# A change to a kernel

A Trainium2 kernel in raw Bass for eight cores. Each change is traced through the code before it is run; then its result is given, and at the end why.

## The inputs

From the reference program:

~~~python
kernel_name = 'mk_prb_d1_jaxref_2048_04d058'
def setup_inputs(seed: int = 0):
    np.random.seed(seed)
    _w = jnp.asarray
    def _L0_attn_setup():
        import jax, jax.numpy as jnp
        import numpy as np
        B, T, HID = (1, 2048, 2048)
        H = 16
        D = HID // H
        EPS = 1e-05
        def _layer_norm(x, eps=1e-05):
            mu = jnp.mean(x, axis=-1, keepdims=True)
            var = jnp.mean((x - mu) ** 2, axis=-1, keepdims=True)
            return (x - mu) * jax.lax.rsqrt(var + eps)
        def _feature_map(x, gamma, beta):
            return _layer_norm(x * gamma + beta)
        key = jax.random.key(seed)
        ks = jax.random.split(key, 8)
        s = HID ** (-0.5)
        return {'hidden_states': jax.random.normal(ks[0], (B, T, HID), jnp.float32), 'Wq': jax.random.normal(ks[1], (HID, HID), jnp.float32) * s, 'Wk': jax.random.normal(ks[2], (HID, HID), jnp.float32) * s, 'Wv': jax.random.normal(ks[3], (HID, HID), jnp.float32) * s, 'Wo': jax.random.normal(ks[4], (HID, HID), jnp.float32) * s, 'gamma': 1.0 + 0.1 * jax.random.normal(ks[5], (D,), jnp.float32), 'beta': 0.1 * jax.random.normal(ks[6], (D,), jnp.float32)}
    _L0_attn_in = _L0_attn_setup()
    def _L0_ffn_setup():
        import jax, jax.numpy as jnp
        import numpy as np
        HIDDEN = 2048
        INTER = 5632
        EPS = 1e-05
        def rms_norm(x, g):
            var = jnp.mean(x * x, axis=-1, keepdims=True)
            return x * jax.lax.rsqrt(var + EPS) * g
        def activation_quant(x):
            scale = 127.0 / jnp.clip(jnp.max(jnp.abs(x), axis=-1, keepdims=True), 1e-05, None)
            return jnp.clip(jnp.round(x * scale), -128, 127) / scale
        def weight_quant(w):
            scale = 1.0 / jnp.clip(jnp.mean(jnp.abs(w)), 1e-05, None)
            return jnp.clip(jnp.round(w * scale), -1, 1) / scale
        def ste(x, q):
            return x + jax.lax.stop_gradient(q - x)
        def bit_linear(x, w, g):
            xn = rms_norm(x, g)
            xq = ste(xn, activation_quant(xn))
            wq = ste(w, weight_quant(w))
            return xq @ wq.T
        key = jax.random.key(seed)
        k1, k2, k3 = jax.random.split(key, 3)
        x = jax.random.normal(k1, (4, 2048, HIDDEN), dtype=jnp.float32)
        gate_w = jax.random.normal(k2, (2 * INTER, HIDDEN), dtype=jnp.float32) * HIDDEN ** (-0.5)
        down_w = jax.random.normal(k3, (HIDDEN, INTER), dtype=jnp.float32) * INTER ** (-0.5)
        gate_norm_w = jnp.ones((HIDDEN,), dtype=jnp.float32)
        down_norm_w = jnp.ones((INTER,), dtype=jnp.float32)
        return {'x': x, 'gate_w': gate_w, 'down_w': down_w, 'gate_norm_w': gate_norm_w, 'down_norm_w': down_norm_w}
    _L0_ffn_in = _L0_ffn_setup()
    _d = {
        "L0_attn_hidden_states": _L0_attn_in["hidden_states"],
        "L0_attn_Wq": _L0_attn_in["Wq"],
        "L0_attn_Wk": _L0_attn_in["Wk"],
        "L0_attn_Wv": _L0_attn_in["Wv"],
        "L0_attn_Wo": _L0_attn_in["Wo"],
        "L0_attn_gamma": _L0_attn_in["gamma"],
        "L0_attn_beta": _L0_attn_in["beta"],
        "L0_ffn_gate_w": _L0_ffn_in["gate_w"],
        "L0_ffn_down_w": _L0_ffn_in["down_w"],
        "L0_ffn_gate_norm_w": _L0_ffn_in["gate_norm_w"],
        "L0_ffn_down_norm_w": _L0_ffn_in["down_norm_w"],
    }
    _x0 = _d["L0_attn_hidden_states"]
    _d["L0_attn_hidden_states"] = jax.random.normal(jax.random.fold_in(jax.random.key(seed), 1), (2, 4096, 2048), dtype=_x0.dtype)
    del _x0
    return _d
~~~

## The kernel

This version passes the check below. Parts that the changes do not touch are left out, as marked.

~~~python
import numpy as np
import ml_dtypes
from contextlib import ExitStack
import concourse.bass as bass
import concourse.mybir as mybir
from concourse.bass_utils import run_bass_kernel_spmd
F32 = mybir.dt.float32
BF16 = mybir.dt.bfloat16
I8 = mybir.dt.int8
AX = mybir.AxisListType
ALU = mybir.AluOpType
ACT = mybir.ActivationFunctionType
T = 4096
DM = 2048
H = 16
HD = 128
INTER = 5632
G2 = 2 * INTER
NT = 32
NOWN = 8
NG = 8
NB = H * NG
EPS = 1e-5
EPS_BF = float(np.float32(EPS).astype(ml_dtypes.bfloat16))
ZEPS = EPS * EPS * HD
CR = 12582912.0
NFI = INTER // 128
NPAIR = INTER // 512
VD = 130
N_GW = DM * G2
N_DW = INTER * DM
class Count:
    def __init__(self, h):
        self.h = h
        self.n = 0
    def did(self, ins, k=1):
        ins.then_inc(self.h, k)
        self.n += k
        return self.n
class Table:
    def __init__(self, known):
        self.known = known
        self.found = {}
    def __setitem__(self, key, n):
        self.found[key] = n
    def __getitem__(self, key):
        return self.known[key] if self.known else 1
def build_nc(known=None):
    nc = bass.Bass("TRN2", target_bir_lowering=False)
    at = Table(known)
    def din(name, shape, dt=F32):
        return nc.dram_tensor(name, shape, dt, kind="ExternalInput").ap()
    def dtmp(name, shape, dt=BF16):
        return nc.dram_tensor(name, shape, dt, kind="Internal").ap()
# ... lines 55 to 69 left out
    outd = nc.dram_tensor("outd", [NOWN * 128, DM], F32, kind="ExternalOutput").ap()
    vsc = dtmp("vsc", [H, 128, NT, VD])
    osc = dtmp("osc", [H, 128, NOWN * 128])
# ... lines 73 to 76 left out
    E = es.enter_context
    def sem(name):
        return Count(E(nc.semaphore(name)))
# ... lines 80 to 92 left out
    s_ow = sem("s_ow")
    s_osb = sem("s_osb")
    s_wo = [sem("s_wo0"), sem("s_wo1")]
    s_gw = [sem(f"s_gw{i}") for i in range(4)]
    s_xq = sem("s_xq")
# ... lines 98 to 105 left out
    def sb(name, cols, dt=F32, at_=None, side=None, parts=128):
        kw = {"side": side} if side else {}
        return (at_ or es).enter_context(nc.sbuf_tensor(name, [parts, cols], dt, **kw))
    def ps(name, at_, dt=F32):
        return at_.enter_context(nc.psum_tensor(name, [128, 512 if dt == F32 else 1024], dt))
# ... lines 111 to 123 left out
    thp = sb("thp", 2)
    thm = sb("thm", 2)
    rs_g = sb("rs_g", 8)
    rsg2 = sb("rsg2", 8)
# ... lines 128 to 145 left out
    wfp = [sb(f"wfp{i}", 1024) for i in range(2)]
# ... lines 147 to 168 left out
    sgn = [sb(f"sgn{i}", 1024, BF16, es_t, "right") for i in range(4)]
# ... lines 170 to 191 left out
    tern = [[sb("terng0", 16 * 512, BF16, es_g), sb("ternu0", 16 * 512, BF16, es_g)]]
    xqT = sb("xqT", NOWN * DM, BF16, es_g)
    dnw_s = sb("dnw_s", INTER, F32, es_g)
    silu = [sb(f"silu{i}", 512, F32, es_g) for i in range(2)]
# ... lines 196 to 199 left out
    O_sb = sb("O_sb", H * NOWN * 128, BF16, es_g)
# ... lines 201 to 206 left out
    gps = [ps(f"gps{i}", es_pg) for i in range(3)]
    ups = [ps(f"ups{i}", es_pg) for i in range(3)]
# ... lines 209 to 244 left out
    V_STORES = [(t // 4, b) for kind, t, b in [(i + (0,))[:3] for i in P1] if kind == "V" and t % 4 == 3]
    V_STORES += [(j, b) for b in (2, 3) for j in range(NG)]
    P1B = [(t, b) for b in (2, 3) for t in range(NT)]
    DEV_AT = {c: s for s, c in enumerate(range(5, 56, 7))}
    XQ_AT = {c: s for s, c in enumerate(range(9, 60, 7))}
    def width(n, half):
        return (4 * half + 4 - max(n % NG, 4 * half)) * 128
    def steps(n):
        return [(half, slot) for half in (0, 1) if n % NG < 4 * half + 4 for slot in range(4)]
    def diag(n, half):
        return half == (n % NG) // 4
    TH_BLOCK = 14 * NG + 1
    LAG = 3
    NS2 = 6
    SEQ = [("v", 0, 0, 0)]
    SHARE = {}
    LASTX, VX, UX = {}, {0: 0}, {}
    for n in range(NB):
        st = steps(n)
        for i, (half, slot) in enumerate(st):
# ... lines 265 to 271 left out
            if i == 4 and n == TH_BLOCK:
                SEQ.append(("t", n, 0, 0))
    def jobs_of(n):
        h, j = divmod(n, NG)
        got = [("k", n + 2, 0)] if n + 2 < NB else []
        if j >= 6 and h + 1 < H:
            got.append(("q", h + 1, j - 6))
        return got
    JOBS = [("k", 0, 0), ("q", 0, 0), ("q", 0, 1), ("k", 1, 0)]
    for n in range(NB):
        JOBS += jobs_of(n)
    JOB = {key: c for c, key in enumerate(JOBS)}
    O_TILES = [(0, 1, 2), (3, 4, 5), (6, 7)]
    O_LAST = {2: 0, 5: 1, 7: 2}
    def o_at(c):
        return c // 3, (c % 3) * VD
    N_G, N_D = 176, 88
# ... lines 289 to 298 left out
    N_S = N_1 + 64
    ABS_V = {}
# ... lines 301 to 305 left out
    NPAIRS = 8 * NPAIR
    PAIRS_AT = {}
# ... lines 308 to 311 left out
    NCH = NPAIR * NOWN
    CH_AT = {it: [c for c in range(NCH) if 2 + c // 3 == it] for it in range(4 * NOWN + 1)}
    NDT = 4 * (NFI // 2)
    DT_AT = {q: [q + 6] if q + 6 < NDT else [] for q in range(NDT)}
    DT_AT[0] = [4, 5, 6]
    DOWN_ORDER = {m: [1, 3, 5, 7, 0, 2, 4, 6] if m < 3 else list(range(NOWN)) for m in range(4)}
    DT_LAST = 4
    def barrier(eng, n):
        eng.sem_inc(bar.h, 1)
        eng.wait_ge(bar.h, 5 * n)
    def sync_program(sp):
# ... lines 323 to 325 left out
        def load_abs(a):
            if a >= N_S + 4:
                sp.wait_ge(dve.h, at["abs", a - 4])
            else:
                sp.wait_ge(act.h, at["abs", N_S - 1])
            k = (a - N_S) % 4
            at["abs_in", a] = s_abs[k].did(sp.dma_start(
                out=wfp[k][:], in_=gwt_r[:, a * 1024:(a + 1) * 1024]), 16)
# ... lines 334 to 347 left out
        def load_w(q):
            h, i = divmod(q, 4)
            src = wk_r if i < 2 else wq_r
            if q >= 2:
                sp.wait_ge(dve.h, at["fold", q - 2])
            at["wst", q] = s_wst[q % 2].did(sp.dma_start(
                out=wst[q % 2][:], in_=src[:, h * DM + (i % 2) * 1024:h * DM + (i % 2 + 1) * 1024]), 16)
        def store_xq(s):
            sp.wait_ge(act.h, at["xq_s", s])
            at["xqw0", s] = s_xqw[0].did(sp.dma_start(out=xqsc[s][:, 0:8, :], in_=xqst[0]), 16)
            sp.wait_ge(dve.h, at["xq_v", s])
            at["xqw", s] = s_xqw[1].did(sp.dma_start(out=xqsc[s][:, 8:16, :], in_=xqst[1]), 16)
# ... lines 360 to 373 left out
        def load_v(n):
            h, j = divmod(n, NG)
            if n >= 4:
                sp.wait_ge(pe.h, at["v_free", n - 4])
            at["v", n] = s_v[n % 4].did(sp.dma_start(out=vt[n % 4][:], in_=vsc[h, :, 4 * j:4 * j + 4, :]), 16)
        def store_o(h):
            sp.wait_ge(dve.h, at["ot_out", h])
            at["ow", h] = s_ow.did(sp.dma_start(out=osc[h], in_=oT[:]), 16)
        for n in range(3):
            load_v(n)
        load_w(4)
        load_w(5)
        for a in range(N_S, N_S + 4):
            load_abs(a)
        for n in range(NB):
            h, j = divmod(n, NG)
            for a in ABS_V.get(n - 1, ()):
                if a + 4 < N_G:
                    load_abs(a + 4)
            if n + 3 < NB:
                load_v(n + 3)
            if j < 4 and 4 * (h + 1) + j + 2 < 4 * H:
                load_w(4 * (h + 1) + j + 2)
            if j == 3 and h:
                store_o(h - 1)
            if n == 15 * NG + 2:
                sp.wait_ge(pe.h, at["job", JOB["k", 15 * NG + 3, 0]])
                for s in range(NOWN):
                    at["xq"] = s_xq.did(sp.dma_start(out=xqT[:, s * DM:(s + 1) * DM], in_=xqsc[s]), 16)
            if n == 15 * NG + 4:
                sp.wait_ge(pe.h, at["job", JOB["k", 15 * NG + 5, 0]])
                at["dnw"] = s_dnw.did(sp.dma_start(out=dnw_s[:], in_=dnwin), 16)
        store_o(H - 1)
        def store_h(it):
            g, s = divmod(it, NOWN)
            sp.wait_ge(dve.h, at["hg", it])
            at["hgw", it] = s_hgw[it % 4].did(sp.dma_start(
                out=hgscr[s][:, g * 512:(g + 1) * 512], in_=hgb[it % 4][:]), 16)
        sp.wait_ge(s_ow.h, s_ow.n)
        sp.wait_ge(pe.h, at["p2_mm"])
        sp.wait_ge(act.h, at["act_p2"])
        at["osb"] = s_osb.did(sp.dma_start(
            out=O_sb.ap().rearrange("p (h c) -> p h c", h=H), in_=osc.rearrange("h p c -> p h c")), 16)
        def load_abs_d(it):
            if it >= 2:
                sp.wait_ge(act.h, at["abs_d", it - 2])
            at["abs_in_d", it] = s_absD[it % 2].did(sp.dma_start(
                out=wfx[it % 2][:], in_=dwt_r[:, it * 1024:(it + 1) * 1024]), 16)
        load_abs_d(0)
        load_abs_d(1)
        for it in range(NCH):
            store_h(it)
            if it + 2 < NCH:
                load_abs_d(it + 2)
        for k in range(4):
            sp.wait_ge(s_hgw[k].h, s_hgw[k].n)
        def load_h(c):
            jc, s = divmod(c, NOWN)
            if c >= 6:
                sp.wait_ge(dve.h, at["hq", c - 6])
            at["hgr", c] = s_hgr[c % 6].did(sp.dma_start(
                out=hgr[c % 6][:], in_=hgscr[s][:, jc * 512:(jc + 1) * 512]), 16)
        def store_a(it):
            m, s = divmod(it, NOWN)
            if it % 2:
                sp.wait_ge(dve.h, at["wo_out", it])
            else:
                sp.wait_ge(act.h, at["wo_out", it])
            at["aw", it] = s_aw[it % 3].did(sp.dma_start(
                out=asc[s][:, m * 512:(m + 1) * 512], in_=atb[it % 3][:]), 16)
        sp.wait_ge(dve.h, at["hmax", NCH - 1])
        sp.wait_ge(act.h, at["abs_d", NCH - 1])
        for c in range(6):
            load_h(c)
        for it in range(4 * NOWN):
            if it:
                store_a(it - 1)
            for c in CH_AT[it + 1]:
                if c + 6 < NCH:
                    load_h(c + 6)
        store_a(4 * NOWN - 1)
# ... lines 455 to 457 left out
        def load_addends(m):
            for s in range(NOWN):
                if m:
                    sp.wait_ge(dve.h, at["xa_free", m - 1, s])
                s_xo[m % 2].did(sp.dma_start(
                    out=xob[s][:], in_=xown[s * 128:(s + 1) * 128, m * 512:(m + 1) * 512]), 16)
                at["xo", m] = s_xo[m % 2].did(sp.dma_start(
                    out=atr[s][:], in_=asc[s][:, m * 512:(m + 1) * 512]), 16)
# ... lines 466 to 475 left out
    def pool_program(po):
        def load_wv(m, free):
            if free is not None:
                po.wait_ge(pe.h, at[free])
            for f4 in range(4):
                at["wv", m, f4] = s_wv[m % 2][f4].did(po.dma_start(
                    out=wvb[m % 2][:, f4 * 2048:(f4 + 1) * 2048],
                    in_=wv_r[:, m * 8192 + f4 * 2048:m * 8192 + (f4 + 1) * 2048]), 16)
        load_wv(0, None)
        po.wait_ge(s_x[1].h, at["x", 1])
        load_wv(1, None)
        load_wv(2, ("v_mm", NT - 1, 0))
        load_wv(3, ("v_mm", NT - 1, 1))
        for s in range(1, NOWN):
            po.wait_ge(dve.h, at["xqb", s - 1])
            at["x", NT + s] = s_xw.did(po.dma_start(out=xf[0][:], in_=xown[s * 128:(s + 1) * 128, :]), 16)
        def load_pair(p):
            for u in range(2):
                i = 2 * p + u
                if i >= 4 and u == 0:
                    po.wait_ge(act.h, at["tern_read", i - 4])
                elif i >= 4:
                    po.wait_ge(dve.h, at["tern_read", i - 4])
                at["tern_in", i] = s_gw[i % 4].did(po.dma_start(
                    out=wfp[i % 4][:], in_=gwt_r[:, i * 1024:(i + 1) * 1024]), 16)
        po.wait_ge(s_misc.h, at["misc"])
        for x, (kind, n, half, slot) in enumerate(SEQ):
            if kind == "s" and diag(n, half):
                u = UX[x]
                po.wait_ge(act.h, at["s_read", x])
                at["mask", u] = pool.did(po.tensor_tensor(
                    s2[u % NS2][:, 0:128], s2[u % NS2][:, 0:128], maskb[:, slot * 128:(slot + 1) * 128], ALU.mult))
            if n == 14 * NG + 6 and x == LASTX[n]:
                for k in range(2):
# ... lines 510 to 515 left out
        def load_wo(m):
            if m < 2:
                po.wait_ge(pe.h, at["up", (NPAIR - 1) * NOWN - 1])
            else:
                po.wait_ge(pe.h, at["wo_free", m - 2])
            at["wo", m] = s_wo[m % 2].did(
                po.dma_start(out=wosb[m % 2][:], in_=wot_r[:, m * 8192:(m + 1) * 8192]), 16)
        def load_down(q):
            i = 2 * NPAIRS + q
            if q % 2 == 0:
                po.wait_ge(act.h, at["tern_read", i - 4])
            else:
                po.wait_ge(dve.h, at["tern_read", i - 4])
            at["tern_in", i] = s_gw[i % 4].did(po.dma_start(
                out=wfp[i % 4][:], in_=dwt_r[:, q * 1024:(q + 1) * 1024]), 16)
# ... lines 531 to 538 left out
    def tensor_program(te):
# ... lines 540 to 542 left out
        def transpose_tile(t):
            te.wait_ge(dve.h, at["ln", t])
            for b in range(2):
                if t:
                    if b == 0:
                        te.wait_ge(act.h, at["tp", t - 1, 0])
                    else:
                        te.wait_ge(dve.h, at["tp", t - 1, 1])
                for f in range(8):
                    ins = te.transpose(tp_ps[b][:, f * 128:(f + 1) * 128],
                                       xnb[t % 2][:, (b * 8 + f) * 128:(b * 8 + f + 1) * 128], ident[:])
                at["tp_mm", t, b] = pe.did(ins)
        def transpose_xq(s):
            te.wait_ge(dve.h, at["xqb", s])
            for b in range(2):
                if b == 0:
                    te.wait_ge(act.h, at["xq_s", s - 1] if s else at["tp", NT - 1, 0])
                else:
                    te.wait_ge(dve.h, at["xq_v", s - 1] if s else at["tp", NT - 1, 1])
                for f in range(8):
                    ins = te.transpose(tp_ps[b][:, f * 128:(f + 1) * 128],
                                       xnb[0][:, (b * 8 + f) * 128:(b * 8 + f + 1) * 128], ident[:])
                at["xq_mm", s, b] = pe.did(ins)
# ... lines 566 to 584 left out
        for c, (t, b) in enumerate(P1B):
            values(t, b)
            if c in XQ_AT:
                transpose_xq(XQ_AT[c])
        def project(key, lo, hi):
            kind, a, half = key
            c = JOB[key]
            h, j = divmod(a, NG) if kind == "k" else (a, 0)
            for f in range(lo, hi):
                if f == 0:
                    te.wait_ge(dve.h, at["w", kind, h])
                    if c >= 2:
                        te.wait_ge(dve.h, at["job_out", c - 2])
                    else:
                        te.wait_ge(act.h, at["v_copy", 127])
                        te.wait_ge(act.h, at["xq_s", NOWN - 1])
                        te.wait_ge(dve.h, at["xq_v", NOWN - 1])
                if kind == "k":
                    ins = te.matmul(j_ps[c % 2][:], wkf[h % 2][:, f * 128:(f + 1) * 128],
                                    xv[:, j, f, :], start=(f == 0), stop=(f == 15))
                else:
                    ins = te.matmul(j_ps[c % 2][:], wqf[:, f * 128:(f + 1) * 128],
                                    xv[:, 4 * half:4 * half + 4, f, 0:128], start=(f == 0), stop=(f == 15))
                if f == 15:
                    at["job", c] = pe.did(ins)
# ... lines 610 to 629 left out
        def output(x):
            kind, n, half, slot = SEQ[x]
            if kind != "s":
                return
            h, j = divmod(n, NG)
            u, w = UX[x], width(n, half)
            te.wait_ge(act.h, at["s_read", x])
            te.wait_ge(s_v[n % 4].h, at["v", n])
            if j == 0 and slot == 0:
                start_outputs(h, half)
            tiles = list(range(4 * half + 4 - w // 128, 4 * half + 4))
            if diag(n, half):
                tiles = tiles[1:] + tiles[:1]
            for c in tiles:
                if c == j:
                    te.wait_ge(pool.h, at["mask", u])
                bank, col = o_at(c)
                lo = w - (4 * half + 4 - c) * 128
                ins = te.matmul(o_ps[bank][:, col:col + HD + 1], s2[u % NS2][:, lo:lo + 128],
                                vt[n % 4][:, slot * VD:slot * VD + HD + 1], start=False, stop=(c == j and slot == 3 and j in O_LAST))
            at["o", u] = pe.did(ins)
            if half == 1 and slot == 3:
                at["v_free", n] = pe.n
            if slot == 3 and j in O_LAST and diag(n, half):
                at["z", h, O_LAST[j]] = pe.n
        def start_outputs(h, half):
            te.wait_ge(dve.h, at["qsq", h, half])
            for c in range(4 * half, 4 * half + 4):
                bank, col = o_at(c)
                if c % 3 == 0 and h:
                    te.wait_ge(dve.h, at["O", h - 1, bank])
                te.matmul(o_ps[bank][:, col:col + HD + 1], qsq[h % 2][:, c * 128:(c + 1) * 128],
                          eps_bf[:, 0:HD + 1], start=(c % 3 == 0), stop=False)
        def transpose_o(h):
            te.wait_ge(dve.h, at["O", h, 2])
            if h:
                te.wait_ge(dve.h, at["ot_out", h - 1])
            for c in range(NOWN):
                ins = te.transpose(ot_ps[:, c * 128:(c + 1) * 128], oq[:, c * 128:(c + 1) * 128], ident[:])
            at["ot", h] = pe.did(ins)
        for key in JOBS[0:4]:
            project(key, 0, 16)
        for x in range(len(SEQ)):
            score(x)
            if x in SHARE:
                n, (i, of) = SEQ[x][1], SHARE[x]
                jobs = jobs_of(n)
                lo, hi = 16 * len(jobs) * i // of, 16 * len(jobs) * (i + 1) // of
                for q, key in enumerate(jobs):
                    project(key, max(0, min(16, lo - 16 * q)), max(0, min(16, hi - 16 * q)))
            if x >= LAG:
                output(x - LAG)
            if x in SHARE and n % NG == 1 and i == 0 and n > NG:
                transpose_o(n // NG - 1)
        for x in range(len(SEQ) - LAG, len(SEQ)):
            output(x)
        at["p2_mm"] = pe.n
        te.wait_ge(s_xq.h, at["xq"])
        te.wait_ge(act.h, at["s_read", len(SEQ) - 1])
        te.wait_ge(dve.h, at["job_out", len(JOBS) - 1])
        te.wait_ge(dve.h, at["O", H - 1, 0])
        te.wait_ge(dve.h, at["O", H - 1, 1])
        for it in range(NCH):
            g, s = divmod(it, NOWN)
            b, r = it % 3, g % 2
            if it >= 3:
                te.wait_ge(act.h, at["silu", it - 3])
            for f in range(16):
                if s == 0 and f % 2 == 0:
                    te.wait_ge(dve.h, at["tern", 8 * g + f // 2, 0])
                ins = te.matmul(gps[b][:], xqT[:, s * DM + f * 128:s * DM + (f + 1) * 128],
                                tern[r][0][:, f * 512:(f + 1) * 512], start=(f == 0), stop=(f == 15))
            at["gate", it] = pe.did(ins)
            if it == 0:
                transpose_o(H - 1)
            if it >= 3:
                te.wait_ge(dve.h, at["h", it - 3])
            for f in range(16):
                if s == 0 and f % 2 == 0:
                    te.wait_ge(dve.h, at["tern", 8 * g + f // 2, 1])
                ins = te.matmul(ups[b][:], xqT[:, s * DM + f * 128:s * DM + (f + 1) * 128],
                                tern[r][1][:, f * 512:(f + 1) * 512], start=(f == 0), stop=(f == 15))
            at["up", it] = pe.did(ins)
        te.wait_ge(s_osb.h, at["osb"])
        te.wait_ge(dve.h, at["ot_out", H - 1])
        for it in range(4 * NOWN):
            m, s = divmod(it, NOWN)
            if s == 0:
                te.wait_ge(s_wo[m % 2].h, at["wo", m])
            if it >= 2 and it % 2 == 0:
                te.wait_ge(act.h, at["wo_out", it - 2])
            elif it >= 2:
                te.wait_ge(dve.h, at["wo_out", it - 2])
            for hc in range(16):
                ins = te.matmul(wops[it % 2][:], O_sb[:, hc * 1024 + s * 128:hc * 1024 + (s + 1) * 128],
                                wosb[m % 2][:, hc * 512:(hc + 1) * 512], start=(hc == 0), stop=(hc == 15))
            at["wo_mm", it] = pe.did(ins)
# ... lines 727 to 739 left out
        te.wait_ge(dve.h, at["wo_out", 4 * NOWN - 1])
        te.wait_ge(act.h, at["silu", NCH - 1])
        te.wait_ge(dve.h, at["h", NCH - 1])
        def down_tile(q, s):
            m, f2 = divmod(q, NFI // 2)
            for k in range(2):
                f = 2 * f2 + k
                ins = te.matmul(d_ps[s][:], hqT[:, s * INTER + f * 128:s * INTER + (f + 1) * 128],
                                dtern[q % 8][:, k * 512:(k + 1) * 512], start=(f == 0), stop=(f == NFI - 1))
            return ins
        for q in range(NDT - DT_LAST):
            m, f2 = divmod(q, NFI // 2)
            te.wait_ge(dve.h, at["dtern", q])
            for s in range(NOWN):
                if q == 0 and s == 0:
                    te.wait_ge(dve.h, at["hqT", NCH - 1])
                elif f2 == 0 and m and s % 2 == 0:
                    te.wait_ge(act.h, at["d_out", m - 1, s])
# ... lines 758 to 771 left out
    def vector_program(v):
        def own():
            if dve.n:
                v.wait_ge(dve.h, dve.n)
        did = dve.did
# ... lines 777 to 785 left out
        def scalar1(out, in_, c, op):
            own()
            return did(v.tensor_single_scalar(out, in_, c, op))
        def statistics(i):
            buf = xf[i % 2] if i < NT else xf[0]
            if i <= NT:
                v.wait_ge(s_x[i % 2].h, at["x", i])
            else:
                v.wait_ge(s_xw.h, at["x", i])
            own()
            for c in range(4):
                did(v.bn_stats(bst[:, c * 6:(c + 1) * 6], buf[:, c * 512:(c + 1) * 512]))
            own()
            at["ln_var", i] = did(v.bn_aggr(lnst[:, 0:2], bst[:]))
        def layernorm(t):
            statistics(t)
            v.wait_ge(act.h, at["ln_s", t])
            own()
            did(v.reciprocal(lnst[:, 3:4], lnst[:, 2:3]))
            if t >= 2:
                v.wait_ge(pe.h, at["tp_mm", t - 2, 1])
            own()
            at["ln", t] = did(v.tensor_scalar(xnb[t % 2][:], xf[t % 2][:], lnst[:, 0:1], lnst[:, 3:4],
                                              ALU.subtract, ALU.mult))
        def xq_out(s):
            v.wait_ge(pe.h, at["xq_mm", s, 1])
            if s:
                v.wait_ge(s_xqw[1].h, at["xqw", s - 1])
            own()
            at["xq_v", s] = did(v.tensor_copy(xqst[1], tp_ps[1][:]))
# ... lines 816 to 839 left out
        def fold(q):
# ... lines 841 to 849 left out
            if i < 2 and h >= 2:
                v.wait_ge(pe.h, at["job", JOB["k", NG * (h - 2) + NG - 1, 0]])
            elif i >= 2 and h >= 1:
                v.wait_ge(pe.h, at["job", JOB["q", h - 1, 1]])
            own()
            at["fold", q] = did(v.tensor_tensor(
                dst[:, (i % 2) * 8:(i % 2 + 1) * 8, :], buf,
                wmean.ap().unsqueeze(2).to_broadcast([128, 8, HD]), ALU.subtract))
            at["w", "k" if i < 2 else "q", h] = dve.n
        def projected(c):
            kind, a, half = JOBS[c]
            v.wait_ge(pe.h, at["job", c])
            if kind == "k":
                n = a
                if n >= 3:
                    v.wait_ge(pe.h, at["s", LASTX[n - 3]])
                own()
                at["job_out", c] = at["k", n] = did(v.tensor_single_scalar(
                    kT[n % 3][:], j_ps[c % 2][:], betc[:, 0:1], ALU.add))
                if n >= 2:
                    v.wait_ge(pe.h, at["s", VX[n - 2]])
                own()
                at["ksq", n] = did(v.tensor_tensor(ksq[n % 2][:], kT[n % 3][:], kT[n % 3][:], ALU.mult))
            else:
                h, cols = a, slice(half * 512, (half + 1) * 512)
                if h >= 2:
                    v.wait_ge(pe.h, at["s", LASTX[NG * (h - 1) - 1]])
                    v.wait_ge(pe.h, at["z", h - 2, 2])
                own()
                at["job_out", c] = at["q", h, half] = did(v.tensor_single_scalar(
                    qT[h % 2][:, cols], j_ps[c % 2][:], betc[:, 0:1], ALU.add))
                own()
                at["qsq", h, half] = did(v.scalar_tensor_tensor(
                    qsq[h % 2][:, cols], qT[h % 2][:, cols], EPS / EPS_BF, qT[h % 2][:, cols], ALU.mult, ALU.mult))
        def absolute(a):
            v.wait_ge(s_abs[(a - N_S) % 4].h, at["abs_in", a])
            own()
            at["abs", a] = did(v.reduce_sum(wabs_g[:, a:a + 1], wfp[(a - N_S) % 4][:], axis=AX.X,
                                            apply_absolute_value=True))
        def normalise(h, bank):
            k, c0 = len(O_TILES[bank]), O_TILES[bank][0]
            o = o_ps[bank][:, 0:k * VD].rearrange("p (c d) -> p c d", d=VD)
            r = st1[:, c0:c0 + k]
            v.wait_ge(pe.h, at["z", h, bank])
            own()
            did(v.tensor_single_scalar(r.rearrange("p (c d) -> p c d", d=1), o[:, :, HD:HD + 1], ZEPS, ALU.add))
            own()
            did(v.reciprocal(r, r))
            if h and bank == 0:
                v.wait_ge(pe.h, at["ot", h - 1])
            own()
            at["O", h, bank] = did(v.tensor_tensor(
                oq[:, c0 * 128:(c0 + k) * 128].rearrange("p (c d) -> p c d", d=128), o[:, :, 0:HD],
                r.unsqueeze(2).to_broadcast([128, k, HD]), ALU.mult))
        def turned(h):
            v.wait_ge(pe.h, at["ot", h])
            if h:
                v.wait_ge(s_ow.h, at["ow", h - 1])
            own()
            at["ot_out", h] = did(v.tensor_copy(oT[:], ot_ps[:]))
# ... lines 910 to 937 left out
        def threshold_parts():
            v.wait_ge(act.h, at["act_abs"])
            own()
            at["th_part"] = did(v.reduce_sum(wabs_s[:, 0:1], wabs_g[:], axis=AX.X))
        def threshold(k, n_el):
            th = thp[:, k:k + 1]
            scalar1(th, wsum[:, k:k + 1], 1.0 / n_el, ALU.mult)
            scalar1(th, th, EPS, ALU.max)
            scalar1(th, th, 0.5, ALU.mult)
            at["th", k] = scalar1(thm[:, k:k + 1], th, -1.0, ALU.mult)
        def thresholds():
            v.wait_ge(act.h, at["wsum"])
            threshold(0, N_GW)
            at["rsg2"] = scalar1(rsg2[:], rs_g[:], thp[:, 0:1], ALU.mult)
            scalar1(rsg2u[:], rsg2[:], -2.0, ALU.mult)
        def gate_up_pair(p):
            g, f2 = divmod(p, 8)
            cols = slice(f2 * 1024, (f2 + 1) * 1024)
            w = wfp[(2 * p + 1) % 4]
            v.wait_ge(s_gw[(2 * p + 1) % 4].h, at["tern_in", 2 * p + 1])
            if p >= 16 and f2 == 0:
                v.wait_ge(pe.h, at["up", (g - 2) * NOWN + NOWN - 1])
            elif p == 0:
                v.wait_ge(pe.h, at["job", JOB["q", H - 1, 1]])
                v.wait_ge(pe.h, at["job", JOB["k", 15 * NG + 1, 0]])
            own()
            did(v.tensor_single_scalar(sgn[2][:], w[:], thp[:, 0:1], ALU.is_ge))
            own()
            at["tern_read", 2 * p + 1] = at["tern", p, 1] = did(v.scalar_tensor_tensor(
                tern[g % 2][1][:, cols], w[:], thm[:, 0:1], sgn[2][:], ALU.is_le, ALU.subtract))
            v.wait_ge(act.h, at["sign", 2 * p])
            own()
            at["tern_add", 2 * p] = at["tern", p, 0] = did(v.tensor_add(
                tern[g % 2][0][:, cols], sgn[0][:], sgn[1][:]))
        for n in range(NB):
            h, j = divmod(n, NG)
            if j < 4 and h + 1 < H:
                fold(4 * (h + 1) + j)
            if j == 0 and h:
                normalise(h - 1, 2)
# ... lines 978 to 980 left out
                normalise(h, 0)
            if j == 7:
                normalise(h, 1)
            for a in ABS_V.get(n, ()):
                absolute(a)
            if n == TH_BLOCK - 1:
                threshold_parts()
            if n == TH_BLOCK + 1:
                thresholds()
            if h == H - 1:
                gate_up_pair(j)
            for key in jobs_of(n):
                projected(JOB[key])
        normalise(H - 1, 2)
        v.wait_ge(s_dnw.h, at["dnw"])
        for it in range(NCH):
            g, s = divmod(it, NOWN)
            if it == 1:
                turned(H - 1)
            for p in PAIRS_AT[it]:
                gate_up_pair(p)
            v.wait_ge(act.h, at["silu", it])
            v.wait_ge(pe.h, at["up", it])
            if it >= 2:
                v.wait_ge(act.h, at["h_sq", it - 2])
            own()
            at["h", it] = did(v.scalar_tensor_tensor(hh[it % 2][:], ups[it % 3][:], rsg2u[:, s:s + 1],
                                                     silu[it % 2][:], ALU.mult, ALU.mult))
            if it >= 4:
                v.wait_ge(s_hgw[it % 4].h, at["hgw", it - 4])
            own()
            at["hg", it] = did(v.tensor_tensor(hgb[it % 4][:], hh[it % 2][:], dnw_s[:, g * 512:(g + 1) * 512],
                                               ALU.mult))
            own()
            at["hmax", it] = did(v.reduce_max(mxh[:, s * NPAIR + g:s * NPAIR + g + 1], hgb[it % 4][:], axis=AX.X,
                             apply_absolute_value=True))
        v.wait_ge(act.h, at["h_sq", NCH - 1])
        own()
        did(v.reduce_sum(st1[:, 0:8].rearrange("p (s o) -> p s o", o=1),
                         ssqh.ap().rearrange("p (s g) -> p s g", s=NOWN), axis=AX.X))
        did(v.reduce_max(st2[:, 0:8].rearrange("p (s o) -> p s o", o=1),
                         mxh.ap().rearrange("p (s g) -> p s g", s=NOWN), axis=AX.X))
        at["h_ms"] = scalar1(st1[:, 0:8], st1[:, 0:8], 1.0 / INTER, ALU.mult)
        v.wait_ge(act.h, at["h_rt"])
        own()
        did(v.reciprocal(st1[:, 0:8], st1[:, 8:16]))
        own()
        did(v.tensor_tensor(st2[:, 0:8], st2[:, 0:8], st1[:, 0:8], ALU.mult))
        scalar1(st2[:, 0:8], st2[:, 0:8], EPS, ALU.max)
        own()
# ... lines 1031 to 1034 left out
        scalar1(rsd2[:], st2[:, 0:8], 1.0 / 127.0, ALU.mult)
        v.wait_ge(act.h, at["abs_d", NCH - 1])
        own()
        at["th_part_d"] = did(v.reduce_sum(wabs_s[:, 1:2], wabs_d[:], axis=AX.X))
        def down_chunk(q):
# ... lines 1040 to 1049 left out
            w = wfp[i % 4]
            v.wait_ge(s_gw[i % 4].h, at["tern_in", i])
            own()
            did(v.tensor_scalar(sgn[2][:], w[:], thp[:, 1:2], 2.0, ALU.is_ge, ALU.mult))
            at["tern_read", i] = did(v.tensor_scalar(sgn[3][:], w[:], thm[:, 1:2], 2.0, ALU.is_le, ALU.mult))
            own()
            at["dtern", q] = did(v.tensor_sub(dtern[q % 8][:], sgn[2][:], sgn[3][:]))
        for it in range(4 * NOWN):
# ... lines 1058 to 1103 left out
    def scalar_program(sc):
        def own():
            if act.n:
                sc.wait_ge(act.h, act.n)
        did = act.did
        sc.wait_ge(dve.h, at["memset"])
        xv = xnT.ap().rearrange("p (j f c) -> p j f c", j=NG, f=16)
        def deviation(t):
            sc.wait_ge(dve.h, at["ln_var", t])
            at["ln_s", t] = did(sc.activation(lnst[:, 2:3], lnst[:, 1:2], ACT.Sqrt, bias=EPS))
        def deviation_rms(s):
            sc.wait_ge(dve.h, at["ln_var", NT + s])
            at["ln_s", NT + s] = did(sc.activation(lnst[:, 2:3], lnst[:, 1:2], ACT.Sqrt, bias=EPS * EPS,
                                                   scale=1.0 + EPS))
# ... lines 1118 to 1134 left out
        def load_abs(a):
            at["abs_in", a] = s_absS[a % 2].did(sc.dma_start(
                out=wfp[a % 2][:], in_=gwt_r[:, a * 1024:(a + 1) * 1024]), 16)
        def absolute(a):
            sc.wait_ge(s_absS[a % 2].h, at["abs_in", a])
            at["abs", a] = did(sc.activation(wfp[a % 2][:], wfp[a % 2][:], ACT.Abs,
                                             accum_out=wabs_g[:, a:a + 1]))
            if a + 2 < N_S:
                own()
                load_abs(a + 2)
        deviation(0)
        deviation(1)
        for i, item in enumerate(P1):
# ... lines 1148 to 1150 left out
            if item[0] == "T":
                t = item[1]
                sc.wait_ge(pe.h, at["tp_mm", t, 0])
                at["tp", t, 0] = did(sc.copy(
                    xv[:, t // 4, 0:8, (t % 4) * 128:(t % 4 + 1) * 128],
                    tp_ps[0].ap().rearrange("p (f c) -> p f c", f=8)))
                if t + 2 < NT:
                    deviation(t + 2)
# ... lines 1159 to 1170 left out
                s = XQ_AT[c]
                sc.wait_ge(pe.h, at["xq_mm", s, 0])
                if s:
                    sc.wait_ge(s_xqw[0].h, at["xqw0", s - 1])
                at["xq_s", s] = did(sc.copy(xqst[0], tp_ps[0][:]))
        def signs(i, k):
            w = wfp[i % 4]
            sc.wait_ge(s_gw[i % 4].h, at["tern_in", i])
            sc.wait_ge(dve.h, at["th", k])
            if i >= 2:
                sc.wait_ge(dve.h, at["tern_add", i - 2])
            did(sc.activation(sgn[0][:], w[:], ACT.Sign, bias=thm[:, k:k + 1]))
            at["tern_read", i] = at["sign", i] = did(sc.activation(sgn[1][:], w[:], ACT.Sign, bias=thp[:, k:k + 1]))
        for x, (kind, n, half, slot) in enumerate(SEQ):
            sc.wait_ge(pe.h, at["s", x])
            c = (n % 4) * 4
            if kind == "t":
                at["s_read", x] = at["wsum"] = did(sc.copy(wsum[:, 0:1], s_ps[x % 2][:, 0:1]))
            elif kind == "v":
                at["s_read", x] = did(sc.activation(lnv[:, c:c + 4], s_ps[x % 2][:, 0:4], ACT.Ln,
                                                    scale=1.0 / HD, bias=EPS))
                own()
                at["rk", n] = did(sc.activation(rk[:, c:c + 4], lnv[:, c:c + 4], ACT.Exp, scale=-0.5))
            else:
                u, w = UX[x], width(n, half)
                if u >= NS2:
                    sc.wait_ge(pe.h, at["o", u - NS2])
                sc.wait_ge(act.h, at["rk", n])
                at["s_read", x] = did(sc.activation(s2[u % NS2][:, 0:w], s_ps[x % 2][:, 0:w], ACT.Square,
                                                    scale=rk[:, c + slot:c + slot + 1]))
                if n >= 15 * NG and half == 1 and slot == 1:
                    signs(2 * (n - 15 * NG), 0)
        at["act_p2"] = act.n
        for it in range(NCH):
            g, s = divmod(it, NOWN)
            for p in PAIRS_AT[it]:
                signs(2 * p, 0)
            sc.wait_ge(pe.h, at["gate", it])
            sc.wait_ge(dve.h, at["rsg2"])
            if it >= 2:
                sc.wait_ge(dve.h, at["h", it - 2])
            at["silu", it] = did(sc.activation(silu[it % 2][:], gps[it % 3][:], ACT.Silu, scale=rsg2[:, s:s + 1]))
            sc.wait_ge(dve.h, at["h", it])
            at["h_sq", it] = did(sc.activation(hdump[:], hh[it % 2][:], ACT.Square,
                                               accum_out=ssqh[:, s * NPAIR + g:s * NPAIR + g + 1]))
            sc.wait_ge(s_absD[it % 2].h, at["abs_in_d", it])
            at["abs_d", it] = did(sc.activation(wfx[it % 2][:], wfx[it % 2][:], ACT.Abs, accum_out=wabs_d[:, it:it + 1]))
        sc.wait_ge(dve.h, at["h_ms"])
        at["h_rt"] = did(sc.activation(st1[:, 8:16], st1[:, 0:8], ACT.Sqrt, bias=EPS))
        for it in range(4 * NOWN):
            if it == 3:
                sc.wait_ge(pe.h, at["wsum_d"])
                at["wsum", 1] = did(sc.copy(wsum[:, 1:2], d_ps[0][:, 0:1]))
            for c in CH_AT[it + 1]:
# ... lines 1225 to 1227 left out
                at["h8", c] = did(sc.activation(hgr[c % 6][:], hgr[c % 6][:], ACT.Identity,
                                                scale=qsh[:, s:s + 1], bias=CR))
            if it % 2 == 0:
                sc.wait_ge(pe.h, at["wo_mm", it])
# ... lines 1232 to 1234 left out
            if it in (4 * NOWN - 4, 4 * NOWN - 2):
                signs(2 * NPAIRS + it - (4 * NOWN - 4), 1)
        for q in range(NDT):
            m, f2 = divmod(q, NFI // 2)
            for d in DT_AT[q]:
                if d % 2 == 0:
                    signs(2 * NPAIRS + d, 1)
            if f2 == NFI // 2 - 1:
                for s in range(0, NOWN, 2):
# ... lines 1244 to 1258 left out
_NC_CACHE = None
def _chunk_major_gw(gw):
    gwt = np.ascontiguousarray(gw.T)
    g3 = gwt.reshape(8, 2, 128, 22, 512)
    arr = np.empty((128, 11, 8, 2, 2, 512), dtype=np.float32)
    arr[:, :, :, 0] = g3[:, :, :, 0:11].transpose(2, 3, 0, 1, 4)
    arr[:, :, :, 1] = g3[:, :, :, 11:22].transpose(2, 3, 0, 1, 4)
    return np.ascontiguousarray(arr.reshape(128, 176 * 1024))
def _chunk_major_dw(dw):
    dwt = np.ascontiguousarray(dw.T)
    d3 = dwt.reshape(22, 2, 128, 4, 512)
    dr = d3.transpose(2, 3, 0, 1, 4)
    return np.ascontiguousarray(dr).reshape(128, 88 * 1024)
def _columns(w):
    return np.ascontiguousarray(w.T.reshape(16, 128, 4, 512).transpose(1, 2, 0, 3).reshape(128, 4 * 16 * 512))
def _heads(w):
    return np.ascontiguousarray(w.T.reshape(16, 128, H, HD).transpose(1, 2, 0, 3).reshape(128, H * DM))
# ... lines 1276 to 1313 left out
def kernel(**inputs):
    global _NC_CACHE
    in_maps, own_tiles_all = _host_prepare(inputs)
    if _NC_CACHE is None:
        _NC_CACHE = build_nc()
# ... lines 1319 to 1328 left out
~~~

## The check

Each version is built for the chip and then run in the instruction-level simulator with its race detector on. The run must end, and the outputs must be finite and agree with the reference within bounds. A version can fail by a data race, a semaphore race, a deadlock, NaN or inf, wrong values, a read of memory that it has not written, or a refusal by the build. The simulator fills memory that was never written with NaN and refuses most reads of bytes that still belong to an earlier tile.

## Change 1, to the kernel above

~~~diff
--- before.py
+++ after.py
@@ -492,7 +492,7 @@
         def load_pair(p):
             for u in range(2):
                 i = 2 * p + u
-                if i >= 4 and u == 0:
+                if i >= 20 and u == 0:
                     po.wait_ge(act.h, at["tern_read", i - 4])
                 elif i >= 4:
                     po.wait_ge(dve.h, at["tern_read", i - 4])
@@ -667,6 +667,21 @@
             for c in range(NOWN):
                 ins = te.transpose(ot_ps[:, c * 128:(c + 1) * 128], oq[:, c * 128:(c + 1) * 128], ident[:])
             at["ot", h] = pe.did(ins)
+        def gate_up(it, u, lo, hi):
+            g, s = divmod(it, NOWN)
+            bank = ups[it % 3] if u else gps[(it + 2) % 3]
+            if lo == 0 and it >= 3:
+                if u:
+                    te.wait_ge(dve.h, at["h", it - 3])
+                else:
+                    te.wait_ge(act.h, at["silu", it - 3])
+            for f in range(lo, hi):
+                if s == 0 and f % 2 == 0:
+                    te.wait_ge(dve.h, at["tern", 8 * g + f // 2, u])
+                ins = te.matmul(bank[:], xqT[:, s * DM + f * 128:s * DM + (f + 1) * 128],
+                                tern[g % 2][u][:, f * 512:(f + 1) * 512], start=(f == 0), stop=(f == 15))
+            if hi == 16:
+                at["up" if u else "gate", it] = pe.did(ins)
         for key in JOBS[0:4]:
             project(key, 0, 16)
         for x in range(len(SEQ)):
@@ -677,6 +692,11 @@
                 lo, hi = 16 * len(jobs) * i // of, 16 * len(jobs) * (i + 1) // of
                 for q, key in enumerate(jobs):
                     project(key, max(0, min(16, lo - 16 * q)), max(0, min(16, hi - 16 * q)))
+                if n >= NB - 2:
+                    if n == NB - 2 and i == 0:
+                        te.wait_ge(s_xq.h, at["xq"])
+                        te.wait_ge(dve.h, at["job_out", len(JOBS) - 1])
+                    gate_up(0, n - NB + 2, 3 * i, 3 * i + 3)
             if x >= LAG:
                 output(x - LAG)
             if x in SHARE and n % NG == 1 and i == 0 and n > NG:
@@ -684,32 +704,17 @@
         for x in range(len(SEQ) - LAG, len(SEQ)):
             output(x)
         at["p2_mm"] = pe.n
-        te.wait_ge(s_xq.h, at["xq"])
         te.wait_ge(act.h, at["s_read", len(SEQ) - 1])
-        te.wait_ge(dve.h, at["job_out", len(JOBS) - 1])
         te.wait_ge(dve.h, at["O", H - 1, 0])
         te.wait_ge(dve.h, at["O", H - 1, 1])
-        for it in range(NCH):
-            g, s = divmod(it, NOWN)
-            b, r = it % 3, g % 2
-            if it >= 3:
-                te.wait_ge(act.h, at["silu", it - 3])
-            for f in range(16):
-                if s == 0 and f % 2 == 0:
-                    te.wait_ge(dve.h, at["tern", 8 * g + f // 2, 0])
-                ins = te.matmul(gps[b][:], xqT[:, s * DM + f * 128:s * DM + (f + 1) * 128],
-                                tern[r][0][:, f * 512:(f + 1) * 512], start=(f == 0), stop=(f == 15))
-            at["gate", it] = pe.did(ins)
-            if it == 0:
-                transpose_o(H - 1)
-            if it >= 3:
-                te.wait_ge(dve.h, at["h", it - 3])
-            for f in range(16):
-                if s == 0 and f % 2 == 0:
-                    te.wait_ge(dve.h, at["tern", 8 * g + f // 2, 1])
-                ins = te.matmul(ups[b][:], xqT[:, s * DM + f * 128:s * DM + (f + 1) * 128],
-                                tern[r][1][:, f * 512:(f + 1) * 512], start=(f == 0), stop=(f == 15))
-            at["up", it] = pe.did(ins)
+        for u in range(2):
+            gate_up(0, u, 12, 16)
+        gate_up(1, 0, 0, 16)
+        transpose_o(H - 1)
+        gate_up(1, 1, 0, 16)
+        for it in range(2, NCH):
+            for u in range(2):
+                gate_up(it, u, 0, 16)
         te.wait_ge(s_osb.h, at["osb"])
         te.wait_ge(dve.h, at["ot_out", H - 1])
         for it in range(4 * NOWN):
@@ -965,6 +970,15 @@
             own()
             at["tern_read", 2 * p + 1] = at["tern", p, 1] = did(v.scalar_tensor_tensor(
                 tern[g % 2][1][:, cols], w[:], thm[:, 0:1], sgn[2][:], ALU.is_le, ALU.subtract))
+            if p < 8:
+                w = wfp[2 * p % 4]
+                v.wait_ge(s_gw[2 * p % 4].h, at["tern_in", 2 * p])
+                own()
+                did(v.tensor_scalar(sgn[2][:], w[:], thp[:, 0:1], 2.0, ALU.is_ge, ALU.mult))
+                at["tern_read", 2 * p] = did(v.tensor_scalar(sgn[3][:], w[:], thm[:, 0:1], 2.0, ALU.is_le, ALU.mult))
+                own()
+                at["tern", p, 0] = did(v.tensor_sub(tern[g % 2][0][:, cols], sgn[2][:], sgn[3][:]))
+                return
             v.wait_ge(act.h, at["sign", 2 * p])
             own()
             at["tern_add", 2 * p] = at["tern", p, 0] = did(v.tensor_add(
@@ -987,15 +1001,15 @@
                 threshold_parts()
             if n == TH_BLOCK + 1:
                 thresholds()
+            for key in jobs_of(n):
+                projected(JOB[key])
             if h == H - 1:
                 gate_up_pair(j)
-            for key in jobs_of(n):
-                projected(JOB[key])
         normalise(H - 1, 2)
         v.wait_ge(s_dnw.h, at["dnw"])
         for it in range(NCH):
             g, s = divmod(it, NOWN)
-            if it == 1:
+            if it == 2:
                 turned(H - 1)
             for p in PAIRS_AT[it]:
                 gate_up_pair(p)
@@ -1177,7 +1191,7 @@
             w = wfp[i % 4]
             sc.wait_ge(s_gw[i % 4].h, at["tern_in", i])
             sc.wait_ge(dve.h, at["th", k])
-            if i >= 2:
+            if i > 16:
                 sc.wait_ge(dve.h, at["tern_add", i - 2])
             did(sc.activation(sgn[0][:], w[:], ACT.Sign, bias=thm[:, k:k + 1]))
             at["tern_read", i] = at["sign", i] = did(sc.activation(sgn[1][:], w[:], ACT.Sign, bias=thp[:, k:k + 1]))
@@ -1198,8 +1212,6 @@
                 sc.wait_ge(act.h, at["rk", n])
                 at["s_read", x] = did(sc.activation(s2[u % NS2][:, 0:w], s_ps[x % 2][:, 0:w], ACT.Square,
                                                     scale=rk[:, c + slot:c + slot + 1]))
-                if n >= 15 * NG and half == 1 and slot == 1:
-                    signs(2 * (n - 15 * NG), 0)
         at["act_p2"] = act.n
         for it in range(NCH):
             g, s = divmod(it, NOWN)
@@ -1209,7 +1221,7 @@
             sc.wait_ge(dve.h, at["rsg2"])
             if it >= 2:
                 sc.wait_ge(dve.h, at["h", it - 2])
-            at["silu", it] = did(sc.activation(silu[it % 2][:], gps[it % 3][:], ACT.Silu, scale=rsg2[:, s:s + 1]))
+            at["silu", it] = did(sc.activation(silu[it % 2][:], gps[(it + 2) % 3][:], ACT.Silu, scale=rsg2[:, s:s + 1]))
             sc.wait_ge(dve.h, at["h", it])
             at["h_sq", it] = did(sc.activation(hdump[:], hh[it % 2][:], ACT.Square,
                                                accum_out=ssqh[:, s * NPAIR + g:s * NPAIR + g + 1]))
~~~

### Trace

1. The hunks, in order:
   - Pool `load_pair`: for even `i`, the wait on `act` `tern_read` starts at `i >= 20`. `i` = 4..19 wait on `dve`.
   - PE: new helper `gate_up(it, u, lo, hi)`, with gate bank `gps[(it+2)%3]` and up bank `ups[it%3]`.
   - PE score loop: for `n >= NB-2`, three matmuls of chunk 0 per shared step, with the `xq` and last `job_out` waits moved there.
   - PE chunk loop rewritten: chunk 0 finishes with `f` 12..15, and `transpose_o(H-1)` sits between gate 1 and up 1.
   - DVE `gate_up_pair`: `p < 8` computes the gate ternary itself, with `sgn[2]` and `sgn[3]`.
   - DVE: `projected` now precedes `gate_up_pair`; `turned(H-1)` moves from `it == 1` to `it == 2`.
   - ACT: the `tern_add` wait starts at `i > 16`, `signs` leaves the score loop, and silu reads `gps[(it+2)%3]`.

2. Pool `load_pair`. `i` = 4, 6, .., 18 read `at["tern_read", i-4]` for 0, 2, .., 14, which DVE now sets for p = 0..7. `i` = 20 reads entry 16, which ACT's `signs(16, 0)` sets. Odd entries stay on DVE, so engine and key agree at both ends. The calls in block 15 are partly left out.

3. New DVE branch. For p = 0 it waits `s_gw[0]` for `tern_in` 0, then `own()`, so the earlier `scalar_tensor_tensor` has finished with `sgn[2]`. Two `tensor_scalar` ops write `sgn[2]` and `sgn[3]`; `own()` precedes `tensor_sub`. The next pair's `own()` covers the old read of `sgn[3]`. Values: 2·(w ≥ th) − 2·(w ≤ −th) is −2, 0 or 2, the range of the two Sign results summed, so the scale `rsg2` still fits. The operands are SBUF with pointer scalar and immediate, as in `down_chunk`'s printed lines.

4. Names dropped. `at["sign", 2p]` and `at["tern_add", 2p]` no longer exist for p < 8. Printed readers: the code after `return` (p ≥ 8 only) and `signs` with `i > 16`, so `i` = 18 reads `tern_add` 16, which pair 8 sets. The down path starts at `i` = 176 and reads 174, from pair 87. None is missing.

5. Early matmuls on PE. Blocks 126 and 127 have j = 6, 7, so `steps` gives only half 1, four slots. If `SHARE` gives i = 0..3 (its building is left out), `f` covers 0..11, and `gate_up(0, u, 12, 16)` completes the group. Only `f` = 0 has `start`, only `f` = 15 has `stop`. Tern entries needed in the blocks are pairs 0..5; DVE makes pair 5 in its iteration n = 125. Does PE then wait on something that waits on PE? `job_out` of the last job is k 127, projected in PE block 125; `xq` is issued in SP's n = 122 after job k 123. DVE's later `normalise(15, 1)` waits for an output of block 125, and comes after pair 5. No cycle shows in the printed lines.

6. PSUM banks. Chunk 0 writes `gps[2]` and `ups[0]` after the last `job_out`; the other banks are first written after the `s_read`, `O` 0 and `O` 1 waits. That fits `gps[2]` and `ups[0]` lying on the two `j_ps` banks, but the allocation order is not wholly printed. From `it` = 3, gate waits `silu` `it-3` on the same bank: chunk 3 and chunk 0 both use `gps[2]`. ACT reads with the same index.

7. `turned(H-1)` at `it == 2`. Question: who needs `at["ot_out", H-1]` before DVE reaches its third chunk?
   - PE: `ot` 15 is signalled after gate 1 and before up 1. `transpose_o` needs `O` 15,2, made before the DVE chunk loop. PE itself reads `ot_out` 15 only before the Wo loop. Harmless there.
   - SP: `store_o(H - 1)` runs `sp.wait_ge(dve.h, at["ot_out", h])` with h = 15. Behind it in SP's program come the `s_ow`, `p2_mm` and `act_p2` waits, the `O_sb` load, and only then `load_abs_d(0)` and `load_abs_d(1)`.
   - ACT: in chunk `it` = 0 it does silu 0, waits `h` 0, does `h_sq` 0, then `sc.wait_ge(s_absD[it % 2].h, at["abs_in_d", it])`. That count of 16 on `s_absD[0]` comes from `load_abs_d(0)`, whose only printed issuer is SP.

8. The chunk loop run by hand:
   - DVE `it` = 0: silu 0 and up 0 arrive; it writes `h` 0, `hg` 0, `hmax` 0.
   - ACT `it` = 0: `h_sq` 0 completes, then ACT stands at `abs_in_d` 0.
   - SP: stands in `store_o(15)` at `ot_out` 15, with `load_abs_d(0)` behind it.
   - DVE `it` = 1: the test `it == 2` is false, so no `turned`. After any pairs of `PAIRS_AT[1]` it reaches `v.wait_ge(act.h, at["silu", it])` for silu 1.
   - ACT issues silu 1 only in its `it` = 1, after the `abs_in_d` 0 wait.
   - `turned(15)`, which raises `ot_out` 15, comes in DVE's `it` = 2, behind the silu 1 wait.

   The loop closes: DVE waits for ACT's silu 1, ACT for SP's load of `wfx[0]`, SP for DVE's `ot_out` 15.

9. Does any line break the ring? Each program is run in order, and the Trainium skill says the engines meet only through semaphores. The `dve` count cannot reach `ot_out` 15 early, since the table value is the count after that very `tensor_copy` and DVE issues nothing past its silu 1 wait. `s_absD` gets no other printed increment. In the version before, `turned` ran at the start of `it` = 1, ahead of the silu 1 wait, needing only `ot` 15 from PE and an earlier store; SP then went on and ACT was released. The move by one chunk closes the ring.

10. Remaining place: `signs` with `i` = 16 writes `sgn[0]` and `sgn[1]` without a `tern_add` wait. The first eight pairs no longer touch those two, so no reader is outstanding.

11. Weighing: the ternary, bank and table changes hold as far as printed, with the `j_ps` mapping and `SHARE` unseen. The three-engine ring of step 8 does not depend on timing and sits at the second chunk. The forecast is that the run stops there, with DVE, ACT and SP waiting on each other.

Verdict before the run: it deadlocks (chance of passing: 3 in 100).

### Result

The version deadlocked.

~~~text
DeadlockException: Deadlock detected!
simulate(): machine quiescent with 5 timeline(s) still parked — deadlock:
  Core 0: ACT waits for SP, SP waits for DVE, DVE waits for ACT.
  Core 0: ACT is stuck at I-34831 (EventSemaphore, just before kernel.py:1229): s_absD0 (Sem122) is 0 and must be >= 16. SP I-732 (DMACopy, kernel.py:420) would add 16, but comes 6 instructions after I-726, where SP is stuck; 43 more instructions would add to it.
  Core 0: SP is stuck at I-726 (EventSemaphore, just before kernel.py:381): dve (Sem101) is 1271 and must be >= 1276. DVE I-27367 (TensorTensor, kernel.py:984) would add 1, but comes 2 instructions after I-27365, where DVE is stuck; 941 more instructions would add to it.
  Core 0: DVE is stuck at I-27365 (EventSemaphore, just before kernel.py:984): act (Sem102) is 1339 and must be >= 1342. ACT I-34832 (Activation, kernel.py:1229) would add 1, but comes 1 instruction after I-34831, where ACT is stuck; 627 more instructions would add to it.
  Core 0: PE is stuck at I-18368 (EventSemaphore, just before kernel.py:681): act (Sem102) is 1339 and must be >= 1343. ACT I-34832 (Activation, kernel.py:1229) would add 1, but comes 1 instruction after I-34831, where ACT is stuck; 627 more instructions would add to it.
  Core 0: PL is stuck at I-2586 (EventSemaphore, just before kernel.py:499): act (Sem102) is 1339 and must be >= 1342. ACT I-34832 (Activation, kernel.py:1229) would add 1, but comes 1 instruction after I-34831, where ACT is stuck; 627 more instructions would add to it.
~~~

## Trying a fix

Step 8 found this ring: ACT lacks `s_absD0` 16, SP has `dve` 1271 of 1276 (`ot_out` 15). DVE parks slightly earlier, in pair 10, at `act` 1342 (`sign` 20), before silu 1 (1343). The repair must raise `ot_out` 15 before either wait; restoring `it == 1` does.

~~~diff
--- before.py
+++ after.py
@@ -1010,5 +1010,5 @@
         for it in range(NCH):
             g, s = divmod(it, NOWN)
-            if it == 2:
+            if it == 1:
                 turned(H - 1)
             for p in PAIRS_AT[it]:
~~~

At `it == 1` the copy precedes pair 10 and the silu 1 wait. It needs `ot` 15, which PE signals after gate 1; gate 1 needs no silu, and `normalise(15, 2)` already ran. SP can then load `wfx[0]` and release ACT. The early matmuls and local ternary work stay. The remaining risk is a later fault in the rotated banks, whose allocation is not wholly printed; the printed index pairs agree, so passing is likely. Chance of passing: 93 in 100.

The patched version passed the check.

The run confirms that the ring is gone and no second fault follows; the patched version was not run on a chip. The patch cures the fault and gives up only the one-chunk delay of `turned(H - 1)`. "The repair must raise `ot_out` 15 before either wait" is false: `load_abs_d(0)` put ahead of SP's `store_o(H - 1)`, but still behind the `p2_mm` and `act_p2` waits, would likely open the ring too (not run; the placement of `wfx` is left out). "In pair 10" rests on the left-out `PAIRS_AT`.

## Why change 1 failed

The rule is from the code: each engine runs its program in order, so a wait also holds back everything queued behind it, and in a ring of such waits none can be met. Under `if it == 1:`, `turned(H - 1)` stood ahead of that chunk's pairs and needed only PE's transpose and an earlier store. A chip would hang too: the Trainium skill on debugging hangs lists an unsatisfiable set of semaphore waits as a cause (not run).

The trace in hindsight. The forecast of a deadlock was right. Steps 7 and 9 carry the argument: the move of `turned` to `it == 2` closes a ring of DVE, ACT and SP.

Step 8 is false in one link: DVE does not get through the pairs to the silu 1 wait, but stands inside `gate_up_pair`, at the `sign` wait. Step 9 repeats the slip with "past its silu 1 wait". The ring is the same, since ACT issues both the Sign pair and silu 1 after its `abs_in_d` 0 wait.

`PAIRS_AT` is left out, so the pair could not be read there. Step 5 rested on the unseen `SHARE` and step 6 on an unseen bank order; the patched version keeps both parts of the change and passed, so neither hid a fault that the check finds.

To carry over. When a producing step is moved later in one engine's program, list the waits that it now stands behind and what is queued behind its consumer's wait, and check whether any of those waits depends, directly or through other engines, on that queued work.
